# Decoder block with Green-function mixing, decayed attention, cross-attention and gated experts

A Trainium2 kernel in raw Bass, and a series of changes to it. Each change is traced through the code, then its result is given.

The kernel computes its Green-function terms once, then walks 32 sequences in G = 8 groups of four, with one group loop on each engine. Every tensor-engine result of the group loop is a named job in `JOBS`, and job n uses PSUM bank n % 8. Per bank, `full` counts finished fills and `free` counts finished drains: `take` holds the tensor engine until earlier jobs on the bank have been drained, `filled` holds the reader until the job is written, and `drained` holds a consumer until the drained copy is complete. ACT and the vector engine drain the banks, Pool computes the layer-norm scales and the residual and bf16 helper buffers, and SP loads the context and mask and stores the outputs. Group buffers are allocated after the setup scratch has been closed, and `green_ready` marks the end of the Green-function work in that scratch.

## The inputs

The reference program's inputs, by name, type and shape:

~~~text
x: float32 [32, 128, 128]
ctx_1024: float32 [32, 128, 128]
mask_BxS2_ik1: int32 [32, 128]
L0_attn_ln1_g: float32 [128]
L0_attn_ln1_b: float32 [128]
L0_attn_ln2_g: float32 [128]
L0_attn_ln2_b: float32 [128]
L0_attn_ln3_g: float32 [128]
L0_attn_ln3_b: float32 [128]
L0_attn_w_pot: float32 [128, 2]
L0_attn_b_pot: float32 [2]
L0_attn_w_bk: float32 [2, 128]
L0_attn_b_bk: float32 [128]
L0_attn_w_qkv: float32 [128, 1536]
L0_attn_b_qkv: float32 [1536]
L0_attn_w_out: float32 [512, 128]
L0_attn_b_out: float32 [128]
L0_attn_w_ff1: float32 [128, 512]
L0_attn_b_ff1: float32 [512]
L0_attn_w_ff2: float32 [512, 128]
L0_attn_b_ff2: float32 [128]
L0_xattn_Wq: float32 [128, 128]
L0_xattn_bq: float32 [128]
L0_xattn_Wk: float32 [128, 128]
L0_xattn_bk: float32 [128]
L0_xattn_Wv: float32 [128, 128]
L0_xattn_bv: float32 [128]
L0_xattn_Wo: float32 [128, 128]
L0_xattn_bo: float32 [128]
L0_ffn_Wr: float32 [8, 128]
L0_ffn_W1: float32 [8, 512, 128]
L0_ffn_b1: float32 [8, 512]
L0_ffn_W2: float32 [8, 128, 512]
L0_ffn_b2: float32 [8, 128]
~~~

## The kernel

This version passes the check below. Parts that the changes do not touch are left out, as marked.

~~~python
from contextlib import ExitStack
import numpy as np
import concourse.bass as bass
from concourse import mybir
F32 = mybir.dt.float32
BF16 = mybir.dt.bfloat16
I32 = mybir.dt.int32
ALU = mybir.AluOpType
ACT = mybir.ActivationFunctionType
AX = mybir.AxisListType
P = 128
SEQS = 32
T = 4
G = SEQS // T
GT = T * P
HEADS, HD = 8, 64
PAIRS = HEADS // 2
XH, XD = 16, 8
XC = XH // 4
FF = 512
FC = FF // P
EXP = 8
ETA, DT, GAMMA_FLOOR, EPS = 0.1, 0.01, 0.1, 1e-5
XSCALE = XD ** -0.5
MASKED = -100.0
CL = 8
CN = P // CL
FAR = 1.0e5
JOBS = (
# ... lines 30 to 46 left out
NB = 8
BANK = {name: n % NB for n, name in enumerate(JOBS)}
NTH = {name: n // NB for n, name in enumerate(JOBS)}
PER_GROUP = [sum(1 for b in BANK.values() if b == n) for n in range(NB)]
def bass_decoder(nc, A):
    ctx = ExitStack()
    with ctx:
        def sb(name, shape, dt=F32):
            return ctx.enter_context(nc.sbuf_tensor(name, shape, dt))
        def sem(name):
            return ctx.enter_context(nc.semaphore(name))
        bank = [ctx.enter_context(nc.psum_tensor(f"bank{n}", [P, 512], F32)) for n in range(NB)]
# ... lines 59 to 120 left out
        Y = sb("Y", [2 * SEQS, CL + 2, 2, 2, CN])
# ... lines 122 to 124 left out
        C = sb("C", [2 * SEQS, CN, 2, 2, 4])
        Cs = sb("Cs", [2 * SEQS, CN, 16])
        cmax, crec = sb("cmax", [2 * SEQS, CN]), sb("crec", [2 * SEQS, CN])
        S = sb("S", [2 * SEQS, CN + 1, 4])
# ... lines 129 to 131 left out
        Z = sb("Z", [2 * SEQS, CL + 1, 4, CN])
# ... lines 133 to 140 left out
        fold_id = sb("fold_id", [2 * SEQS, SEQS])
        den = sb("den", [P, 2, SEQS])
        ga, gb = sb("ga", [P, SEQS]), sb("gb", [P, SEQS])
        ctx.close()
        ctx = group_ctx
# ... lines 146 to 167 left out
        ctxT = sb("ctxT", [P, GT])
        xa, xab = sb("xa", [P, T, P]), sb("xab", [P, T, P])
        qp, kp = qT, kT
        qp_b, kp_b = sb("qp_b", [P, XC, GT], BF16), sb("kp_b", [P, XC, GT], BF16)
        qm = [sb(f"qm{n}", [P, XC, P]) for n in range(2)]
        cT = [sb(f"cT{n}", [P, XC, P]) for n in range(2)]
        rsum = sb("rsum", [P, T, XH])
        cx = sb("cx", [P, T, XH, XD])
        cxT = sb("cxT", [P, GT])
        xb = sb("xb", [P, T, P])
        top8 = sb("top8", [P, T, 8])
        lg = sb("lg", [P, T, EXP])
        keep = sb("keep", [P, T, EXP])
# ... lines 181 to 187 left out
        out_sb = sb("out_sb", [P, T, P])
        full = [sem(f"bank{n}_full") for n in range(NB)]
        free = [sem(f"bank{n}_drained") for n in range(NB)]
        pre_loaded = sem("pre_loaded")
        x_loaded = [sem(f"x_loaded{q}") for q in range(4)]
        weights_loaded = sem("weights_loaded")
        ctx_loaded = sem("ctx_loaded")
        zseq_loaded = sem("zseq_loaded")
        mask_loaded, maskb_ready = sem("mask_loaded"), sem("maskb_ready")
        out_stored = sem("out_stored")
        pool_const = sem("pool_const")
        wpotg_ready, wpotc_ready = sem("wpotg_ready"), sem("wpotc_ready")
        wmean_mm, potbias_mm, potbias_ready = sem("wmean_mm"), sem("potbias_mm"), sem("potbias_ready")
        lnb_ready = sem("lnb_ready")
        zrow_mm, zrow_copied = sem("zrow_mm"), sem("zrow_copied")
        bn1_ready, mv1_ready, vare1_ready, rstd1_ready = (
            sem("bn1_ready"), sem("mv1_ready"), sem("vare1_ready"), sem("rstd1_ready"))
        zpos_mm, zlink = sem("zpos_mm"), sem("zlink")
        z_ready, zln_ready, gamma_ready = sem("z_ready"), sem("zln_ready"), sem("gamma_ready")
        abs_done, exp_done = sem("abs_done"), sem("exp_done")
        drow_mm, scan_link, frac_ready, den_mm, green_ready = (
            sem("drow_mm"), sem("scan_link"), sem("frac_ready"), sem("den_mm"), sem("green_ready"))
        folded = sem("folded")
        bias_mm, bias_ready = sem("bias_mm"), sem("bias_ready")
        xbk_ready = sem("xbk_ready")
        x1_part = sem("x1_part")
        cumg_ready = sem("cumg_ready")
        sum_ready = sem("sum_ready")
        bn_ready = sem("bn_ready")
        mv_ready = sem("mv_ready")
# ... lines 218 to 221 left out
            sem("x1b_ready"), sem("xf_ready"), sem("xsum_ready"), sem("xab_ready"))
        qpb_ready, kpb_ready = sem("qpb_ready"), sem("kpb_ready")
        negmax_ready = sem("negmax_ready")
        rsum_ready = sem("rsum_ready")
        lsh_ready, lex_ready, gate_link, gate_ready = (
            sem("lsh_ready"), sem("lex_ready"), sem("gate_link"), sem("gate_ready"))
        dve_held, pool_held = sem("dve_held"), sem("pool_held")
        LN2, LN3, LNA, LNB, LNC = range(5)
        NLN = 5 * T
        def take(pe, g, name):
            b = BANK[name]
            pe.wait_ge(free[b], g * PER_GROUP[b] + NTH[name])
            return bank[b]
        def filled(eng, g, name):
            b = BANK[name]
            eng.wait_ge(full[b], g * PER_GROUP[b] + NTH[name] + 1)
            return bank[b]
        def drained(eng, g, name):
            b = BANK[name]
            eng.wait_ge(free[b], g * PER_GROUP[b] + NTH[name] + 1)
        block = ctx.enter_context(nc.Block())
        PRE_LOADS = [
            (xT_all[:, :], A["xT"]), (w_pot[:, :], A["w_pot"]), (b_pot[:, :], A["b_pot"]),
            (ln1_g[:, :], A["ln1_g"]), (ln1_b[:, :], A["ln1_b"]), (ident[:, :], A["ident"]),
            (antid[:, :], A["antid"]), (fold_id[:, :], A["fold_id"]),
        ]
        LOADS = [
# ... lines 249 to 251 left out
            (ln3_g[:, :], A["ln3_g"]), (ln3_b[:, :], A["ln3_b"]),
            (w_bk_bc[:, 0, :], A["w_bk"][0:1, :].broadcast_to([P, P])),
            (w_bk_bc[:, 1, :], A["w_bk"][1:2, :].broadcast_to([P, P])),
            (b_bk_bc[:, :], A["b_bk"].broadcast_to([P, P])),
            (w_qkv[:, :], A["w_qkv"]), (b_qk[:, :], A["b_qk"]), (b_v_row[:, :], A["b_v"]),
            (w_out[:, :, :], A["w_out"]), (b_out_bc[:, :], A["b_out"].broadcast_to([P, P])),
            (w_ff1[:, :], A["w_ff1"]), (b_ff1[:, :], A["b_ff1"]), (w_ff2[:, :, :], A["w_ff2"]),
            (b_ff2_bc[:, :], A["b_ff2"].broadcast_to([P, P])),
            (wq_pad[:, :, :], A["wq_pad"]), (wk_pad[:, :, :], A["wk_pad"]),
            (bq_pad[:, :], A["bq_pad"]), (bk_pad[:, :], A["bk_pad"]),
# ... lines 262 to 267 left out
        def _(sp):
            for dst, src in PRE_LOADS:
                sp.dma_start(dst, src).then_inc(pre_loaded, 16)
            for q in range(4):
                sp.dma_start(x_all[:, 8 * q:8 * q + 8, :],
                             A["x"][:, 8 * q:8 * q + 8, :]).then_inc(x_loaded[q], 16)
            sp.wait_ge(zrow_copied, G)
            for n in range(2):
                sp.dma_start(zpot_seq[SEQS * n:SEQS * n + SEQS, :],
                             zpot_row[n:n + 1, :].rearrange("a (s p) -> a s p", p=P)
                             ).then_inc(zseq_loaded, 16)
            sp.wait_ge(green_ready, 1)
            sp.dma_start(ctxT[:, :], A["ctxT"][:, 0:GT]).then_inc(ctx_loaded, 16)
            sp.dma_start(mask_i[:, :], A["mask"][:, 0:GT]).then_inc(mask_loaded, 16)
            with sp.Fori(0, G - 1) as g:
                filled(sp, g, "cv")
                sp.dma_start(ctxT[:, :], A["ctxT"][:, bass.ds(g * GT + GT, GT)]).then_inc(ctx_loaded, 16)
                sp.dma_start(mask_i[:, :], A["mask"][:, bass.ds(g * GT + GT, GT)]).then_inc(mask_loaded, 16)
                sp.wait_ge(xn_ready, g * NLN + NLN)
                sp.dma_start(A["out"][:, bass.ds(g * T, T), :], out_sb[:, :, :]).then_inc(out_stored, 16)
            sp.wait_ge(xn_ready, G * NLN)
            sp.dma_start(A["out"][:, SEQS - T:SEQS, :], out_sb[:, :, :]).then_inc(out_stored, 16)
            sp.wait_ge(out_stored, 16 * G)
        @block.scalar
        def _(act):
            for dst, src in LOADS:
                act.dma_start(dst, src).then_inc(weights_loaded, 16)
# ... lines 295 to 306 left out
            with act.Fori(0, G) as g:
                def drain(name, dst, func=ACT.Copy, bias=None, scale=1.0, src=None):
                    b = filled(act, g, name)
                    src_ap = b[:, :] if src is None else src(b)
                    kw = {} if bias is None else {"bias": bias}
                    nc.scalar.activation(dst, src_ap, func, scale=scale, **kw).then_inc(
                        free[BANK[name]], 1)
                drain("xh2T", xnT[:, :])
                drain("decay", decay[:, :, :].rearrange("p t n -> p (t n)"), ACT.Exp, scale=-DT)
                for p in range(PAIRS):
                    drain(f"q{p}", qT[:, p, :], ACT.Identity, bias=bg_qk[:, p:p + 1])
                for t in range(T):
                    drain(f"hpv{t}", hebT[t % 2][:, :, :].rearrange("p a n -> p (a n)"))
                drain("cv", vpad[:, :, :, 0:XD].rearrange("p t h d -> p (t h) d"),
                      src=lambda b: b[:, :].rearrange("p (n d) -> p n d", d=XD))
                drain("xh3T", xnT[:, :])
                for c in range(FC):
# ... lines 324 to 340 left out
        def _(pool):
# ... lines 342 to 347 left out
            for n in range(2):
                nc.gpsimd.memset(negmax[n][:, :, :], 0.0).then_inc(pool_const, 1)
            pool.wait_ge(pool_const, 8)
            nc.gpsimd.memset(Y[:, 0, 0, 0, :], 1.0).then_inc(pool_const, 1)
            nc.gpsimd.memset(Y[:, 1, 1, 0, :], 1.0).then_inc(pool_const, 1)
            nc.gpsimd.memset(S[:, 0, 2:3], 1.0).then_inc(pool_const, 1)
            nc.gpsimd.memset(vpad[:, :, :, XD:XD + 1], 1.0).then_inc(pool_const, 1)
            pool.wait_ge(mv1_ready, 1)
            nc.gpsimd.tensor_scalar(rstd1[:, :], mv1[:, :, 1], EPS, None, ALU.add).then_inc(vare1_ready, 1)
            pool.wait_ge(vare1_ready, 1)
            nc.gpsimd.tensor_tensor(rstd1[:, :], rstd1[:, :], minus_half[:, :], ALU.pow
                                    ).then_inc(rstd1_ready, 1)
            pool.wait_ge(weights_loaded, 16 * len(LOADS))
            nc.gpsimd.tensor_copy(ident_b[:, :], ident[:, :]).then_inc(folded, 1)
            nc.gpsimd.tensor_copy(future_b[:, :], future[:, :]).then_inc(folded, 1)
            nc.gpsimd.tensor_copy(pos_only_b[:, :], pos_only[:, :]).then_inc(folded, 1)
            pool.wait_ge(green_ready, 1)
            for q in range(4):
                pool.wait_ge(x_loaded[q], 16)
            with pool.Fori(0, G) as g:
                def ln_scale(stage, t):
                    n = stage * T + t
                    pool.wait_ge(mv_ready, g * NLN + n + 1)
                    pool.sem_inc(pool_held, 1)
                    nc.gpsimd.tensor_scalar(vare[:, t:t + 1], mv[:, t, 1:2], EPS, None, ALU.add
                                            ).then_inc(vare_ready, 1)
                    pool.wait_ge(vare_ready, g * NLN + n + 1)
                    nc.gpsimd.tensor_tensor(rstd[:, t:t + 1], vare[:, t:t + 1], minus_half[:, 0:1],
                                            ALU.pow).then_inc(rstd_ready, 1)
                pool.wait_ge(mask_loaded, g * 16 + 16)
                pool.sem_inc(pool_held, 1)
                nc.gpsimd.tensor_copy(mask_b[:, :], mask_i[:, :]).then_inc(maskb_ready, 1)
                nc.gpsimd.tensor_tensor(
                    xbk[:, :, :], x_all[:, bass.ds(g * T, T), :],
                    b_bk_bc[:, :].unsqueeze(1).broadcast_to([P, T, P]), ALU.add).then_inc(xbk_ready, 1)
                nc.gpsimd.tensor_tensor(
                    cumg[:, :, :], gamma[:, bass.ds(g * T, T)].unsqueeze(2).broadcast_to([P, T, P]),
                    tri[:, :].unsqueeze(1).broadcast_to([P, T, P]), ALU.mult).then_inc(cumg_ready, 1)
                for t in range(T):
                    ln_scale(LN2, t)
                nc.gpsimd.tensor_tensor(
                    x1b[:, :, :], x1[:, :, :],
                    b_out_bc[:, :].unsqueeze(1).broadcast_to([P, T, P]), ALU.add).then_inc(x1b_ready, 1)
                nc.gpsimd.tensor_tensor(
                    xf[:, :, :], x_all[:, bass.ds(g * T, T), :],
                    b_ff2_bc[:, :].unsqueeze(1).broadcast_to([P, T, P]), ALU.add).then_inc(xf_ready, 1)
                for t in range(T):
                    ln_scale(LN3, t)
                for c in range(XC):
                    drained(pool, g, f"kp{c}")
                    pool.sem_inc(pool_held, 1)
                    nc.gpsimd.tensor_copy(kp_b[:, c, :], kp[:, c, :]).then_inc(kpb_ready, 1)
                pool.wait_ge(xf_ready, g + 1)
                nc.gpsimd.tensor_tensor(xsum[:, :, :], xf[:, :, :], x2[:, :, :], ALU.add
                                        ).then_inc(xsum_ready, 1)
                for t in range(T):
                    ln_scale(LNA, t)
                for c in range(XC):
                    drained(pool, g, f"qp{c}")
                    pool.sem_inc(pool_held, 1)
                    nc.gpsimd.tensor_copy(qp_b[:, c, :], qp[:, c, :]).then_inc(qpb_ready, 1)
                nc.gpsimd.tensor_tensor(
                    xab[:, :, :], xa[:, :, :],
                    bo_bc[:, :].unsqueeze(1).broadcast_to([P, T, P]), ALU.add).then_inc(xab_ready, 1)
                for t in range(T):
                    ln_scale(LNB, t)
# ... lines 414 to 416 left out
        def _(dve):
            dve.wait_ge(pre_loaded, 16 * len(PRE_LOADS))
            dve.wait_ge(pool_const, 12)
            nc.vector.tensor_scalar(w_potg[:, :], w_pot[:, :], ln1_g[:, 0:1], None, ALU.mult
                                    ).then_inc(wpotg_ready, 1)
            nc.vector.tensor_scalar(lnb_cols[:, 0, :], ones[:, :], ln1_b[:, 0:1], None, ALU.mult
                                    ).then_inc(lnb_ready, 1)
            dve.wait_ge(wmean_mm, 1)
# ... lines 425 to 439 left out
            nc.vector.tensor_tensor(
                zpot[:, :, :], bank[4][:, 0:2 * SEQS].rearrange("p (a s) -> p a s", a=2),
                rstd1[:, :].unsqueeze(1).broadcast_to([P, 2, SEQS]), ALU.mult).then_inc(zlink, 1)
            dve.wait_ge(zlink, 1)
            nc.vector.tensor_scalar(zpot[:, 1, :], zpot[:, 1, :], pot_bias[:, 1:2], None, ALU.add
                                    ).then_inc(z_ready, 1)
            nc.vector.tensor_scalar(diag[:, 0, :], zpot[:, 0, :], pot_bias[:, 0:1], 2.0, ALU.add,
# ... lines 447 to 454 left out
            dve.wait_ge(zlink, 4)
            nc.vector.tensor_scalar(gamma[:, :], gamma[:, :], GAMMA_FLOOR, None, ALU.add
                                    ).then_inc(gamma_ready, 1)
            links = [0]
            def link(ins):
                links[0] += 1
                ins.then_inc(scan_link, 1)
                dve.wait_ge(scan_link, links[0])
# ... lines 463 to 479 left out
            for out_j in range(2):
                yj = Y[:, CL + out_j, :, :, :]
                for out_r, in_r, part, sign in ((0, 0, 0, 1.0), (0, 1, 1, -1.0), (1, 0, 1, 1.0), (1, 1, 0, 1.0)):
                    link(nc.vector.tensor_scalar(
                        C[:, :, out_j, out_r, in_r:in_r + 3:2].rearrange("p c a -> p a c"),
                        yj[:, :, part, :], sign, None, ALU.mult))
            Cf = C[:, :, :, :, :].rearrange("p c a b n -> p c (a b n)")
            link(nc.vector.tensor_reduce(cmax[:, :], Cf, AX.X, ALU.max, apply_absolute_value=True))
            link(nc.vector.reciprocal(crec[:, :], cmax[:, :]))
            link(nc.vector.tensor_tensor(Cs[:, :, :], Cf, crec[:, :].unsqueeze(2).broadcast_to([rows, CN, 16]),
                                         ALU.mult))
            for c in range(CN - 1):
                link(nc.vector.tensor_tensor(
                    Sp[:, :, :], Cs[:, c, :].rearrange("p (o n) -> p o n", o=4),
                    S[:, c, :].unsqueeze(1).broadcast_to([rows, 4, 4]), ALU.mult))
                link(nc.vector.tensor_reduce(S[:, c + 1, :], Sp[:, :, :], AX.X, ALU.add))
            Sc = S[:, 0:CN, :].rearrange("p c (a b) -> p a b c", a=2)
            link(nc.vector.tensor_copy(Sa[:, :, 0, :], Sc[:, :, 0, :]))
            link(nc.vector.tensor_scalar(Sa[:, :, 1, :], Sc[:, :, 1, :], -1.0, None, ALU.mult))
            link(nc.vector.tensor_copy(Sb[:, :, 0, :], Sc[:, :, 1, :]))
            link(nc.vector.tensor_copy(Sb[:, :, 1, :], Sc[:, :, 0, :]))
            Yf = Y[:, 1:CL + 2, :, :, :].rearrange("p j a b c -> p j (a b c)")
            for Sx, Zx, Px in ((Sa, Z, Pr), (Sb, Zb, Pi)):
                link(nc.vector.tensor_tensor(
                    Zx[:, :, :, :].rearrange("p j n c -> p j (n c)"), Yf,
                    Sx[:, :, :, :].rearrange("p a b c -> p (a b c)").unsqueeze(1).broadcast_to(
                        [rows, CL + 1, 4 * CN]), ALU.mult))
                link(nc.vector.tensor_reduce(Px[:, :, :].rearrange("p c j -> p j c"),
# ... lines 508 to 510 left out
            def v3(buf):
                return buf[:, :].rearrange("p (c j) -> p c j", j=CL)
            link(nc.vector.tensor_tensor(v3(ra), pr0, pr0, ALU.mult))
            link(nc.vector.tensor_tensor(v3(rb), pi0, pi0, ALU.mult))
            link(nc.vector.tensor_tensor(rc[:, :], ra[:, :], rb[:, :], ALU.add))
            link(nc.vector.reciprocal(rd[:, :], rc[:, :]))
            for part, (p0, q0, p1, q1, op) in enumerate(((pr1, pr0, pi1, pi0, ALU.add),
                                                         (pi1, pr0, pr1, pi0, ALU.subtract))):
# ... lines 519 to 522 left out
                link(nc.vector.tensor_tensor(frac[SEQS:rows, part, ::-1], rc[SEQS:rows, :], rd[SEQS:rows, :],
                                             ALU.mult))
            nc.vector.tensor_scalar(neg_id[:, :], ident[0:SEQS, 0:SEQS], -1.0, None, ALU.mult
                                    ).then_inc(frac_ready, 1)
            dve.wait_ge(den_mm, 1)
            link(nc.vector.tensor_copy(den[:, :, :].rearrange("p a s -> p (a s)"), bank[6][:, 0:2 * SEQS]))
            link(nc.vector.tensor_tensor(ga[:, :], den[:, 0, :], den[:, 0, :], ALU.mult))
            link(nc.vector.tensor_tensor(gb[:, :], den[:, 1, :], den[:, 1, :], ALU.mult))
            link(nc.vector.tensor_tensor(ga[:, :], ga[:, :], gb[:, :], ALU.add))
            link(nc.vector.reciprocal(gb[:, :], ga[:, :]))
            link(nc.vector.tensor_tensor(green[:, 0, :], den[:, 0, :], gb[:, :], ALU.mult))
            nc.vector.scalar_tensor_tensor(out=green[:, 1, :], in0=den[:, 1, :], scalar=-1.0,
                                           in1=gb[:, :], op0=ALU.mult, op1=ALU.mult).then_inc(green_ready, 1)
            dve.wait_ge(weights_loaded, 16 * len(LOADS))
            nc.vector.tensor_scalar(w_out[:, :, :], w_out[:, :, :], ETA, None, ALU.mult).then_inc(folded, 1)
            nc.vector.tensor_scalar(wq_pad[:, :, :], wq_pad[:, :, :], XSCALE, None, ALU.mult).then_inc(folded, 1)
            nc.vector.scalar_tensor_tensor(out=bq_pad[:, :], in0=bq_pad[:, :], scalar=XSCALE, in1=q_ones[:, :],
                                           op0=ALU.mult, op1=ALU.add).then_inc(folded, 1)
            nc.vector.tensor_tensor(bk_pad[:, :], bk_pad[:, :], k_ones[:, :], ALU.add).then_inc(folded, 1)
            nc.vector.tensor_scalar(lnb_cols[:, 1, :], ones[:, :], ln2_b[:, 0:1], None, ALU.mult
                                    ).then_inc(lnb_ready, 1)
            nc.vector.tensor_scalar(lnb_cols[:, 2, :], ones[:, :], bv_col[:, 0:1], None, ALU.mult
                                    ).then_inc(lnb_ready, 1)
            dve.wait_ge(bias_mm, 1)
# ... lines 547 to 550 left out
            dve.wait_ge(bias_mm, 3)
            nc.vector.tensor_tensor(bg_ff1[:, :], bank[3][:, 0:FC], b_ff1[:, :], ALU.add).then_inc(bias_ready, 1)
            dve.wait_ge(bias_mm, 4)
            nc.vector.tensor_copy(bo_bc[:, :], bank[4][:, 0:P]).then_inc(bias_ready, 1)
            nc.vector.tensor_scalar(w_qkv[:, :], w_qkv[:, :], ln2_g[:, 0:1], None, ALU.mult).then_inc(folded, 1)
            nc.vector.tensor_scalar(w_ff1[:, :], w_ff1[:, :], ln3_g[:, 0:1], None, ALU.mult).then_inc(folded, 1)
            with dve.Fori(0, G) as g:
                def ln_stats(stage, t, src):
                    n = stage * T + t
                    dve.wait_ge(sum_ready, g * NLN + n + 1)
                    nc.vector.bn_stats(stats[:, t, :], src).then_inc(bn_ready, 1)
                    dve.wait_ge(bn_ready, g * NLN + n + 1)
                    dve.sem_inc(dve_held, 1)
                    nc.vector.bn_aggr(mv[:, t, :], stats[:, t, :]).then_inc(mv_ready, 1)
                def ln_apply(stage, t, src, dst):
                    dve.wait_ge(rstd_ready, g * NLN + stage * T + t + 1)
                    nc.vector.tensor_scalar(dst, src, mv[:, t, 0:1], rstd[:, t:t + 1], ALU.subtract,
                                            ALU.mult).then_inc(xn_ready, 1)
                dve.wait_ge(xbk_ready, g + 1)
                for t in range(T):
                    nc.vector.scalar_tensor_tensor(
                        out=x1[:, t, :], in0=w_bk_bc[:, 0, :], scalar=green[:, 0, bass.ds(g * T + t, 1)],
                        in1=xbk[:, t, :], op0=ALU.mult, op1=ALU.add).then_inc(x1_part, 1)
                for t in range(T):
                    dve.wait_ge(x1_part, g * T + t + 1)
                    nc.vector.scalar_tensor_tensor(
                        out=x1[:, t, :], in0=w_bk_bc[:, 1, :], scalar=green[:, 1, bass.ds(g * T + t, 1)],
                        in1=x1[:, t, :], op0=ALU.mult, op1=ALU.add).then_inc(sum_ready, 1)
                    ln_stats(LN2, t, x1[:, t, :])
                for t in range(T):
                    ln_apply(LN2, t, x1[:, t, :], xn[:, t, :])
                for p in range(PAIRS):
                    b = filled(dve, g, f"k{p}")
                    nc.vector.tensor_scalar(kT[:, p, :], b[:, :], bg_qk[:, PAIRS + p:PAIRS + p + 1], None,
                                            ALU.add).then_inc(free[BANK[f"k{p}"]], 1)
                def values(t):
                    b = filled(dve, g, f"v{t}")
                    nc.vector.tensor_tensor(v_sb[:, t, :], b[:, :], bg_v[:, :], ALU.add
                                            ).then_inc(free[BANK[f"v{t}"]], 1)
                def decayed(t):
                    if t == 0:
                        drained(dve, g, "decay")
                    for r in range(2):
                        b = filled(dve, g, f"at{t}r{r}")
                        nc.vector.tensor_tensor(
                            at[t % 2][:, r, :, :], b[:, :].rearrange("p (a n) -> p a n", a=PAIRS),
                            decay[:, t, :].unsqueeze(1).broadcast_to([P, PAIRS, P]), ALU.mult
                        ).then_inc(free[BANK[f"at{t}r{r}"]], 1)
                def heb_sum(t):
                    if t == 0:
                        dve.wait_ge(x1b_ready, g + 1)
                    b = filled(dve, g, f"wo{t}")
                    nc.vector.tensor_tensor(x2[:, t, :], b[:, 0:P], x1b[:, t, :], ALU.add
                                            ).then_inc(free[BANK[f"wo{t}"]], 1)
                    drained(dve, g, f"wo{t}")
                    dve.sem_inc(sum_ready, 1)
                    ln_stats(LN3, t, x2[:, t, :])
                values(0)
                values(1)
                decayed(0)
                values(2)
                values(3)
# ... lines 613 to 623 left out
                for c in range(XC):
                    b = filled(dve, g, f"kp{c}")
                    nc.vector.tensor_scalar(kp[:, c, :], b[:, :], bk_pad[:, c:c + 1], None, ALU.add
                                            ).then_inc(free[BANK[f"kp{c}"]], 1)
                def residual(stage, name, t, dst, other):
                    b = filled(dve, g, name)
                    nc.vector.tensor_tensor(dst, b[:, 0:P], other, ALU.add).then_inc(free[BANK[name]], 1)
                    drained(dve, g, name)
                    dve.sem_inc(sum_ready, 1)
                    ln_stats(stage, t, dst)
                dve.wait_ge(xsum_ready, g + 1)
                for t in range(T):
                    residual(LNA, f"ff2t{t}", t, x2[:, t, :], xsum[:, t, :])
                for t in range(T):
                    ln_apply(LNA, t, x2[:, t, :], xa[:, t, :])
                def maxima(t):
                    for i in range(4):
                        b = filled(dve, g, f"mx{t}i{i}")
                        nc.vector.tensor_reduce(
                            negmax[t % 2][:, i, 16:16 + XC], b[:, :].rearrange("p (c n) -> p c n", c=XC),
                            AX.X, ALU.max, negate=True).then_inc(free[BANK[f"mx{t}i{i}"]], 1)
                    b = filled(dve, g, f"mT{t}")
                    nc.vector.tensor_tensor(
                        qm[t % 2][:, :, :], b[:, 0:P].unsqueeze(1).broadcast_to([P, XC, P]),
                        qp[:, :, t * P:(t + 1) * P], ALU.add).then_inc(free[BANK[f"mT{t}"]], 1)
                def normalise(t):
                    b = filled(dve, g, f"ctT{t}")
                    heads = b[:, :].rearrange("p (h n) -> p h n", n=32)
                    nc.vector.reciprocal(rsum[:, t, :], heads[:, :, XD]).then_inc(rsum_ready, 1)
                    dve.wait_ge(rsum_ready, g * T + t + 1)
                    nc.vector.tensor_tensor(
                        cx[:, t, :, :], heads[:, :, 0:XD],
                        rsum[:, t, :].unsqueeze(2).broadcast_to([P, XH, XD]), ALU.mult
                    ).then_inc(free[BANK[f"ctT{t}"]], 1)
                maxima(0)
                for t in range(T):
                    if t + 1 < T:
                        maxima(t + 1)
                    normalise(t)
# ... lines 663 to 665 left out
                for t in range(T):
                    ln_apply(LNB, t, x2[:, t, :], xb[:, t, :])
                b = filled(dve, g, "rl")
                nc.vector.tensor_copy(lg[:, :, :].rearrange("p t e -> p (t e)"), b[:, 0:T * EXP]
                                      ).then_inc(free[BANK["rl"]], 1)
                drained(dve, g, "rl")
                dve.sem_inc(dve_held, 1)
                for t in range(T):
                    nc.vector.max(top8[:, t, :], lg[:, t, :]).then_inc(gate_link, 1)
                dve.wait_ge(gate_link, g * 8 + 4)
                nc.vector.tensor_tensor(lsh[:, :, :], lg[:, :, :], top8[:, :, 0:1].broadcast_to([P, T, EXP]),
                                        ALU.subtract).then_inc(lsh_ready, 1)
                nc.vector.tensor_tensor(keep[:, :, :], lg[:, :, :], top8[:, :, 1:2].broadcast_to([P, T, EXP]),
                                        ALU.is_ge).then_inc(gate_link, 1)
                dve.wait_ge(gate_link, g * 8 + 5)
# ... lines 681 to 685 left out
                dve.wait_ge(gate_link, g * 8 + 7)
                nc.vector.reciprocal(wrec[:, :], wsum[:, :]).then_inc(gate_link, 1)
                dve.wait_ge(gate_link, g * 8 + 8)
                nc.vector.tensor_tensor(gate[:, :, :], wraw[:, :, :],
                                        wrec[:, :].unsqueeze(2).broadcast_to([P, T, EXP]), ALU.mult
                                        ).then_inc(gate_ready, 1)
                dve.wait_ge(gate_ready, g + 1)
                b = filled(dve, g, "by")
                nc.vector.tensor_tensor(acc[:, :, :].rearrange("p t n -> p (t n)"), b[:, :],
                                        xb[:, :, :].rearrange("p t n -> p (t n)"), ALU.add
                                        ).then_inc(free[BANK["by"]], 1)
                drained(dve, g, "by")
                for e in range(EXP):
# ... lines 699 to 701 left out
                    for t in range(T):
                        ins = nc.vector.scalar_tensor_tensor(
                            out=acc[:, t, :], in0=b[:, t * P:(t + 1) * P], scalar=gate[:, t, e:e + 1],
                            in1=acc[:, t, :], op0=ALU.mult, op1=ALU.add)
                    ins.then_inc(free[BANK[f"y{e}"]], 1)
                drained(dve, g, f"y{EXP - 1}")
                for t in range(T):
                    dve.sem_inc(sum_ready, 1)
                    ln_stats(LNC, t, acc[:, t, :])
                dve.wait_ge(out_stored, g * 16)
                for t in range(T):
                    ln_apply(LNC, t, acc[:, t, :], out_sb[:, t, :])
        @block.tensor
        def _(pe):
            mm = nc.tensor.matmul
            pe.wait_ge(pre_loaded, 16 * len(PRE_LOADS))
# ... lines 718 to 752 left out
                last = mm(bank[3][:, j:j + 1], w_ff1[:, j * P:(j + 1) * P], ln3_b[:, :], start=True, stop=True)
            last.then_inc(bias_mm, 1)
            mm(bank[4][:, 0:P], lnb_cols[:, 2, :], wo_t[:, :], start=True, stop=False)
            mm(bank[4][:, 0:P], ones[0:1, :], bo_row[:, :], start=False, stop=True).then_inc(bias_mm, 1)
            pe.wait_ge(bias_ready, 4)
            pe.wait_ge(folded, 9)
            with pe.Fori(0, G) as g:
                def done(ins, name):
                    ins.then_inc(full[BANK[name]], 1)
                def turn(name, stage, src):
                    for t in range(T):
                        pe.wait_ge(xn_ready, g * NLN + stage * T + t + 1)
                        if t == 0:
                            b = take(pe, g, name)
                        ins = nc.tensor.transpose(b[:, t * P:(t + 1) * P], src[:, t, :], ident[:, :])
                    done(ins, name)
                def wide(name, lhsT, rhs):
                    b = take(pe, g, name)
                    done(mm(b[:, :], lhsT, rhs, start=True, stop=True), name)
# ... lines 772 to 783 left out
                def tile(t):
                    return slice(t * P, (t + 1) * P)
                def values(t):
                    wide(f"v{t}", xnT[:, tile(t)], w_qkv[:, 2 * FF:3 * FF])
                def scores(t):
                    if t == 0:
                        for p in range(PAIRS):
                            drained(pe, g, f"q{p}")
                            drained(pe, g, f"k{p}")
                    for r in range(2):
                        b = take(pe, g, f"at{t}r{r}")
                        rows = slice(HD * r, HD * r + HD)
                        for p in range(PAIRS):
                            ins = mm(b[:, tile(p)], kT[rows, p, tile(t)], qT[rows, p, tile(t)],
                                     start=True, stop=True)
                        done(ins, f"at{t}r{r}")
                def weigh(t):
                    drained(pe, g, f"v{t}")
                    b = take(pe, g, f"hpv{t}")
                    for r in range(2):
                        drained(pe, g, f"at{t}r{r}")
                        for p in range(PAIRS):
                            h = 2 * p + r
                            ins = mm(b[HD * r:HD * r + HD, tile(p)], v_sb[:, t, h * HD:(h + 1) * HD],
                                     at[t % 2][:, r, p, :], start=True, stop=True)
                    done(ins, f"hpv{t}")
                def heb_out(t):
                    drained(pe, g, f"hpv{t}")
                    b = take(pe, g, f"wo{t}")
                    for p in range(PAIRS):
                        ins = mm(b[:, 0:P], hebT[t % 2][:, p, :], w_out[:, p, :], start=(p == 0),
                                 stop=(p == PAIRS - 1))
                    done(ins, f"wo{t}")
# ... lines 817 to 859 left out
                def max_scores(t):
                    if t == 0:
                        pe.wait_ge(qpb_ready, g * XC + XC)
                        pe.wait_ge(kpb_ready, g * XC + XC)
                    for i in range(4):
                        b = take(pe, g, f"mx{t}i{i}")
                        rows = slice(32 * i, 32 * i + 32)
                        for c in range(XC):
                            ins = mm(b[:, tile(c)], qp_b[rows, c, tile(t)], kp_b[rows, c, tile(t)],
                                     start=True, stop=True)
                        done(ins, f"mx{t}i{i}")
                def turn_max(t):
                    for i in range(4):
                        drained(pe, g, f"mx{t}i{i}")
                    b = take(pe, g, f"mT{t}")
                    done(nc.tensor.transpose(b[:, 0:P], negmax[t % 2][:, :, :].rearrange("p i n -> p (i n)"),
                                             ident[:, :]), f"mT{t}")
                def key_scores(t):
                    drained(pe, g, f"mT{t}")
                    for i in range(4):
                        b = take(pe, g, f"st{t}i{i}")
                        rows = slice(32 * i, 32 * i + 32)
                        for c in range(XC):
                            ins = mm(b[:, tile(c)], kp[rows, c, tile(t)], qm[t % 2][rows, c, :],
                                     start=True, stop=True)
                        done(ins, f"st{t}i{i}")
# ... lines 886 to 933 left out
                def expert_out(e):
                    b = take(pe, g, f"y{e}")
                    for c in range(FC):
                        drained(pe, g, f"h{e}c{c}")
                    for t in range(T):
                        for c in range(FC):
                            ins = mm(b[:, tile(t)], hT[e % 2][:, c, tile(t)], w2_t[:, e, c, :],
                                     start=(c == 0), stop=(c == FC - 1))
                    done(ins, f"y{e}")
# ... lines 943 to 948 left out
def host_layout(inp):
# ... lines 950 to 952 left out
    def quadrants(w):
        src = w.reshape(XC, 4, XD, -1)
        dst = np.zeros((XC, 4, 32, src.shape[-1]), w.dtype)
        dst[:, :, :XD] = src
        return c(dst.reshape(XC, P, -1).transpose(2, 0, 1))
# ... lines 958 to 965 left out
    return {
# ... lines 967 to 977 left out
        "fold_id": c(np.tile(np.eye(SEQS, dtype=np.float32), (2, 1))),
# ... lines 979 to 998 left out
def kernel(**inputs):
    import concourse.bacc as bacc
    from concourse.bass_utils import run_bass_kernel_spmd
    arrays = {"in_" + k: np.ascontiguousarray(v) for k, v in host_layout(inputs).items()}
    nc = bacc.Bacc("TRN2", target_bir_lowering=False, num_devices=1)
    A = {k[3:]: nc.dram_tensor(k, v.shape, mybir.dt.from_np(v.dtype), kind="ExternalInput").ap()
         for k, v in arrays.items()}
    A["out"] = nc.dram_tensor("out", (P, SEQS, P), F32, kind="ExternalOutput").ap()
    bass_decoder(nc, A)
    r = run_bass_kernel_spmd(nc, [arrays], core_ids=[0])
    return np.ascontiguousarray(r.results[0]["out"].transpose(1, 0, 2))
~~~

## The check

Each version is built for the chip and then run in the instruction-level simulator with its race detector on. The run must end, and the outputs must be finite and agree with the reference within bounds. A version can fail by a data race (a PSUM bank conflict among them), a semaphore race, a deadlock, NaN or inf, wrong values, a read of memory that it has not written, or a refusal by the build. The simulator fills memory that was never written with NaN and refuses most reads of bytes that still belong to an earlier tile.

## Change 1, to the kernel above

This one passes the check and is taken as given; a later change starts from it.

~~~diff
--- before.py
+++ after.py
@@ -375,7 +375,6 @@
                     nc.gpsimd.tensor_tensor(rstd[:, t:t + 1], vare[:, t:t + 1], minus_half[:, 0:1],
                                             ALU.pow).then_inc(rstd_ready, 1)
                 pool.wait_ge(mask_loaded, g * 16 + 16)
-                pool.sem_inc(pool_held, 1)
                 nc.gpsimd.tensor_copy(mask_b[:, :], mask_i[:, :]).then_inc(maskb_ready, 1)
                 nc.gpsimd.tensor_tensor(
                     xbk[:, :, :], x_all[:, bass.ds(g * T, T), :],
@@ -395,7 +394,6 @@
                     ln_scale(LN3, t)
                 for c in range(XC):
                     drained(pool, g, f"kp{c}")
-                    pool.sem_inc(pool_held, 1)
                     nc.gpsimd.tensor_copy(kp_b[:, c, :], kp[:, c, :]).then_inc(kpb_ready, 1)
                 pool.wait_ge(xf_ready, g + 1)
                 nc.gpsimd.tensor_tensor(xsum[:, :, :], xf[:, :, :], x2[:, :, :], ALU.add
~~~

## Change 2, on top of change 1

~~~diff
--- before.py
+++ after.py
@@ -171,7 +171,7 @@
         qp_b, kp_b = sb("qp_b", [P, XC, GT], BF16), sb("kp_b", [P, XC, GT], BF16)
         qm = [sb(f"qm{n}", [P, XC, P]) for n in range(2)]
         cT = [sb(f"cT{n}", [P, XC, P]) for n in range(2)]
-        rsum = sb("rsum", [P, T, XH])
+        rsum = sb("rsum", [P, XH])
         cx = sb("cx", [P, T, XH, XD])
         cxT = sb("cxT", [P, GT])
         xb = sb("xb", [P, T, P])
@@ -225,7 +225,7 @@
         rsum_ready = sem("rsum_ready")
         lsh_ready, lex_ready, gate_link, gate_ready = (
             sem("lsh_ready"), sem("lex_ready"), sem("gate_link"), sem("gate_ready"))
-        dve_held, pool_held = sem("dve_held"), sem("pool_held")
+        acc_ready = sem("acc_ready")
         LN2, LN3, LNA, LNB, LNC = range(5)
         NLN = 5 * T
         def take(pe, g, name):
@@ -368,7 +368,6 @@
                 def ln_scale(stage, t):
                     n = stage * T + t
                     pool.wait_ge(mv_ready, g * NLN + n + 1)
-                    pool.sem_inc(pool_held, 1)
                     nc.gpsimd.tensor_scalar(vare[:, t:t + 1], mv[:, t, 1:2], EPS, None, ALU.add
                                             ).then_inc(vare_ready, 1)
                     pool.wait_ge(vare_ready, g * NLN + n + 1)
@@ -402,7 +401,6 @@
                     ln_scale(LNA, t)
                 for c in range(XC):
                     drained(pool, g, f"qp{c}")
-                    pool.sem_inc(pool_held, 1)
                     nc.gpsimd.tensor_copy(qp_b[:, c, :], qp[:, c, :]).then_inc(qpb_ready, 1)
                 nc.gpsimd.tensor_tensor(
                     xab[:, :, :], xa[:, :, :],
@@ -558,7 +556,6 @@
                     dve.wait_ge(sum_ready, g * NLN + n + 1)
                     nc.vector.bn_stats(stats[:, t, :], src).then_inc(bn_ready, 1)
                     dve.wait_ge(bn_ready, g * NLN + n + 1)
-                    dve.sem_inc(dve_held, 1)
                     nc.vector.bn_aggr(mv[:, t, :], stats[:, t, :]).then_inc(mv_ready, 1)
                 def ln_apply(stage, t, src, dst):
                     dve.wait_ge(rstd_ready, g * NLN + stage * T + t + 1)
@@ -601,7 +598,7 @@
                     nc.vector.tensor_tensor(x2[:, t, :], b[:, 0:P], x1b[:, t, :], ALU.add
                                             ).then_inc(free[BANK[f"wo{t}"]], 1)
                     drained(dve, g, f"wo{t}")
-                    dve.sem_inc(sum_ready, 1)
+                    nc.vector.nop().then_inc(sum_ready, 1)
                     ln_stats(LN3, t, x2[:, t, :])
                 values(0)
                 values(1)
@@ -627,7 +624,7 @@
                     b = filled(dve, g, name)
                     nc.vector.tensor_tensor(dst, b[:, 0:P], other, ALU.add).then_inc(free[BANK[name]], 1)
                     drained(dve, g, name)
-                    dve.sem_inc(sum_ready, 1)
+                    nc.vector.nop().then_inc(sum_ready, 1)
                     ln_stats(stage, t, dst)
                 dve.wait_ge(xsum_ready, g + 1)
                 for t in range(T):
@@ -647,11 +644,11 @@
                 def normalise(t):
                     b = filled(dve, g, f"ctT{t}")
                     heads = b[:, :].rearrange("p (h n) -> p h n", n=32)
-                    nc.vector.reciprocal(rsum[:, t, :], heads[:, :, XD]).then_inc(rsum_ready, 1)
+                    nc.vector.reciprocal(rsum[:, :], heads[:, :, XD]).then_inc(rsum_ready, 1)
                     dve.wait_ge(rsum_ready, g * T + t + 1)
                     nc.vector.tensor_tensor(
                         cx[:, t, :, :], heads[:, :, 0:XD],
-                        rsum[:, t, :].unsqueeze(2).broadcast_to([P, XH, XD]), ALU.mult
+                        rsum[:, :].unsqueeze(2).broadcast_to([P, XH, XD]), ALU.mult
                     ).then_inc(free[BANK[f"ctT{t}"]], 1)
                 maxima(0)
                 for t in range(T):
@@ -667,7 +664,6 @@
                 nc.vector.tensor_copy(lg[:, :, :].rearrange("p t e -> p (t e)"), b[:, 0:T * EXP]
                                       ).then_inc(free[BANK["rl"]], 1)
                 drained(dve, g, "rl")
-                dve.sem_inc(dve_held, 1)
                 for t in range(T):
                     nc.vector.max(top8[:, t, :], lg[:, t, :]).then_inc(gate_link, 1)
                 dve.wait_ge(gate_link, g * 8 + 4)
@@ -704,7 +700,7 @@
                     ins.then_inc(free[BANK[f"y{e}"]], 1)
                 drained(dve, g, f"y{EXP - 1}")
                 for t in range(T):
-                    dve.sem_inc(sum_ready, 1)
+                    nc.vector.nop().then_inc(sum_ready, 1)
                     ln_stats(LNC, t, acc[:, t, :])
                 dve.wait_ge(out_stored, g * 16)
                 for t in range(T):
~~~

The change shrinks `rsum` to one slice shared by all `t`, drops `dve_held` and `pool_held`, declares `acc_ready`, and replaces vector-engine increments of `sum_ready` with `nop` instructions that carry them. Two things are to be checked: whether each `reciprocal` overwrites `rsum` only after the previous `normalise` has read it, and whether each `nop` raises `sum_ready` only after the data `bn_stats` reads is complete.

`normalise(t)` writes `rsum` with `reciprocal` and reads it in the product into `cx[:, t, :, :]`. The wait `g * T + t + 1` on `rsum_ready` orders that read after that write. The product's own increment goes to `free[BANK[f"ctT{t}"]]`. All four `t` now share one slice of 16 values. At t = 3 `maxima(t + 1)` is skipped, so the product of t = 2 is followed directly by the `reciprocal` of t = 3. Its only wait, `filled(dve, g, "ctT3")`, counts a tensor-engine fill, and `take` for that job asks for releases on its own bank. In the lines printed, neither waits for the product of t = 2. The Trainium skill's vector-engine page says the flush between two ops is not a data-visibility fence, so queue position does not replace a wait. The overwrite of `rsum` races with the earlier read.

Each `nop` for LN3 and LNA follows `drained` on the job whose drain wrote `x2`. Those for LNC follow `drained(dve, g, f"y{EXP - 1}")`, released by the last product in a strict FIFO queue. `sum_ready` rises on finished data, so this place holds.

Verdict: it fails with a data race.

Result: the version failed with a data race.

~~~text
RaceCondition: Single-core race (core 0)
WRITE(rsum) without proper synchronization with prior op READ(rsum) which is DVE instruction #290, but this WRITE is only synchronized with DVE instructions through #289.
Prior Instruction I-1263 : DVE TensorTensor wait:S[rsum_ready]>=R[DVE_tmp_957] out=[dt.float32@cx_set+256:[[512, 128], [1, 128]]] in=[dt.float32@bank6_set:[[512, 128], [32, 16], [1, 8]], dt.float32@rsum_set:[[16, 128], [1, 16], [0, 8]]] op=AluOpType.mult  update:S[bank6_drained]++1
Current Instruction I-1267 : DVE Reciprocal wait:S[bank4_full]>=R[DVE_tmp_1264] out=[dt.float32@rsum_set:[[16, 128], [1, 16]]] in=[dt.float32@bank4_set+8:[[512, 128], [32, 16]]]  update:S[rsum_ready]++1
~~~

## Change 3, to the kernel above

~~~diff
--- before.py
+++ after.py
@@ -195,6 +195,7 @@
         zseq_loaded = sem("zseq_loaded")
         mask_loaded, maskb_ready = sem("mask_loaded"), sem("maskb_ready")
         out_stored = sem("out_stored")
+        out_free = sem("out_free")
         pool_const = sem("pool_const")
         wpotg_ready, wpotc_ready = sem("wpotg_ready"), sem("wpotc_ready")
         wmean_mm, potbias_mm, potbias_ready = sem("wmean_mm"), sem("potbias_mm"), sem("potbias_ready")
@@ -230,7 +231,7 @@
         NLN = 5 * T
         def take(pe, g, name):
             b = BANK[name]
-            pe.wait_ge(free[b], g * PER_GROUP[b] + NTH[name])
+            pe.wait_ge(free[b], g * PER_GROUP[b] + NTH[name] + 1)
             return bank[b]
         def filled(eng, g, name):
             b = BANK[name]
@@ -285,6 +286,8 @@
                 sp.dma_start(mask_i[:, :], A["mask"][:, bass.ds(g * GT + GT, GT)]).then_inc(mask_loaded, 16)
                 sp.wait_ge(xn_ready, g * NLN + NLN)
                 sp.dma_start(A["out"][:, bass.ds(g * T, T), :], out_sb[:, :, :]).then_inc(out_stored, 16)
+                sp.wait_ge(out_stored, g * 16 + 16)
+                sp.sem_inc(out_free, 1)
             sp.wait_ge(xn_ready, G * NLN)
             sp.dma_start(A["out"][:, SEQS - T:SEQS, :], out_sb[:, :, :]).then_inc(out_stored, 16)
             sp.wait_ge(out_stored, 16 * G)
@@ -554,6 +557,7 @@
             nc.vector.tensor_copy(bo_bc[:, :], bank[4][:, 0:P]).then_inc(bias_ready, 1)
             nc.vector.tensor_scalar(w_qkv[:, :], w_qkv[:, :], ln2_g[:, 0:1], None, ALU.mult).then_inc(folded, 1)
             nc.vector.tensor_scalar(w_ff1[:, :], w_ff1[:, :], ln3_g[:, 0:1], None, ALU.mult).then_inc(folded, 1)
+            dve.sem_inc(out_free, 1)
             with dve.Fori(0, G) as g:
                 def ln_stats(stage, t, src):
                     n = stage * T + t
@@ -708,7 +712,7 @@
                 for t in range(T):
                     dve.sem_inc(sum_ready, 1)
                     ln_stats(LNC, t, acc[:, t, :])
-                dve.wait_ge(out_stored, g * 16)
+                dve.wait_ge(out_free, g + 1)
                 for t in range(T):
                     ln_apply(LNC, t, acc[:, t, :], out_sb[:, t, :])
         @block.tensor
@@ -756,6 +760,8 @@
             mm(bank[4][:, 0:P], ones[0:1, :], bo_row[:, :], start=False, stop=True).then_inc(bias_mm, 1)
             pe.wait_ge(bias_ready, 4)
             pe.wait_ge(folded, 9)
+            for b in range(NB):
+                pe.sem_inc(free[b], 1)
             with pe.Fori(0, G) as g:
                 def done(ins, name):
                     ins.then_inc(full[BANK[name]], 1)
~~~

Each `free[b]` gets one initial increment, `take` waits for one more, `drained` is unchanged, and `out_sb` reuse is gated by a new semaphore `out_free`. Two things are to be checked: whether `drained` returns only after the named job's own drain has completed, and whether `out_free` reaches `g + 1` only after every earlier store from `out_sb` has finished.

For a job with K = `g * PER_GROUP[b] + NTH[name]` earlier jobs on its bank, `take` now waits for K + 1. The initial increment supplies one of these and the K earlier drains the rest, so `take` is balanced. `drained` also waits for K + 1, which the initial increment and the K earlier drains reach without the named job. ACT's `drain("xh2T", xnT[:, :])` signals its write through `free[BANK["xh2T"]]`, and a wait on "xh2T" passes before that copy has run. The tensor engine's projections with `w_qkv` then read `xnT` while ACT is still to write it. In group 0 ACT has not yet filled `xnT`, and no wait separates the read from the write.

The vector engine adds one to `out_free` before its loop. SP adds one per trip, after `sp.wait_ge(out_stored, g * 16 + 16)`. A count of g + 1 therefore means that trips 0 to g - 1 have each seen their store finish. The seven trips bring the count to 8, which is what g = 7 needs. This place holds; the race on `xnT` comes from `drained`.

Verdict: it fails with a data race.

Result: the version failed with a data race.

~~~text
RaceCondition: Single-core race (core 0)
WRITE(xnT) without proper synchronization with prior op READ(xnT) which is PE instruction #51, but this WRITE is only synchronized with PE instructions through #40.
Prior Instruction I-1631 :  PE Matmult wait:S[bank7_drained]>=R[PE_tmp_1626] out=[dt.float32@bank7_set:[[512, 128], [1, 512]]] in=[dt.float32@xnT_set:[[512, 128], [1, 512]], dt.float32@w_qkv_set+768:[[1536, 128], [1, 128]]] start_tensor_calc=True stop_tensor_calc=True tile_size=(128, 128) tile_position=(0, 0)  update:S[bank7_full]++1
Current Instruction I-182 : ACT Activation wait:S[bank0_full]>=R[Activation_tmp_179] out=[dt.float32@xnT_set:[[512, 128], [1, 512]]] in=[dt.float32@bank0_set:[[512, 128], [1, 512]], 0, 1, 0] func=ActivationFunctionType.Copy  update:S[bank0_drained]++1
~~~

## Change 4, to the kernel above

~~~diff
--- before.py
+++ after.py
@@ -238,7 +238,7 @@
             return bank[b]
         def drained(eng, g, name):
             b = BANK[name]
-            eng.wait_ge(free[b], g * PER_GROUP[b] + NTH[name] + 1)
+            eng.wait_ge(free[b], g * PER_GROUP[b] + NTH[name] + 2)
         block = ctx.enter_context(nc.Block())
         PRE_LOADS = [
             (xT_all[:, :], A["xT"]), (w_pot[:, :], A["w_pot"]), (b_pot[:, :], A["b_pot"]),
~~~

The threshold in `drained` rises by one, while `take`, `filled` and the increments of `free` stay as they are. Two things are to be checked: whether every `drained` wait can be met by a release that does not itself depend on the waiting engine going on, and whether the last job of each bank in the final group still gets enough releases for its `drained` waits.

Each job is released once, by the drain that adds one to `free[b]`. For a job with K earlier jobs on its bank, `drained` now asks for K + 2: its own release and that of the next job there. In group 0 `drain("xh2T", xnT[:, :])` is ACT's first drain, and it brings the bank's count to 1. The tensor engine, waiting on "xh2T" before it multiplies `xnT`, asks for 2. `BANK` returns to that bank eight names later, and the tensor engine itself must fill that job, behind this wait.

ACT drains "decay" and then parks in `filled` for "q0". The vector engine parks in `filled` for "k0". Both are projections that the parked tensor engine would have to issue. The tensor engine waits for a second release, and ACT and the vector engine wait for fills, so the circle is closed.

The last job of a bank in group 7 would ask for 7 * `PER_GROUP[b]` + `PER_GROUP[b]` - 1 + 2, one more than the 8 * `PER_GROUP[b]` releases that exist. That shortage is never reached, because group 0 already stops.

Verdict: it deadlocks.

Result: the version deadlocked.

~~~text
DeadlockException: Deadlock detected!
simulate(): machine quiescent with 9 timeline(s) still parked — deadlock:
  Core 0: ACT waits for PE, PE waits for ACT.
  The program has branches, so an instruction said to be still to come may never run.
  Core 0: ACT is stuck at I-180 (Activation, kernel.py:312): bank2_full (Sem102) is 0 and must be >= 1. PE I-1614 (Matmult, kernel.py:771) would add 1, but comes 1 instruction after I-1613, where PE is stuck; 17 more instructions would add to it.
  Core 0: PE is stuck at I-1613 (EventSemaphore, just before kernel.py:771): bank0_drained (Sem108) is 1 and must be >= 2. ACT I-176 (Activation, kernel.py:312) adds 1 on each pass of its loop, and ACT is stuck in that loop at I-180; 17 more instructions would add to it.
[cut]
~~~

## Change 5, to the kernel above

~~~diff
--- before.py
+++ after.py
@@ -195,6 +195,7 @@
         zseq_loaded = sem("zseq_loaded")
         mask_loaded, maskb_ready = sem("mask_loaded"), sem("maskb_ready")
         out_stored = sem("out_stored")
+        out_free = sem("out_free")
         pool_const = sem("pool_const")
         wpotg_ready, wpotc_ready = sem("wpotg_ready"), sem("wpotc_ready")
         wmean_mm, potbias_mm, potbias_ready = sem("wmean_mm"), sem("potbias_mm"), sem("potbias_ready")
@@ -238,7 +239,7 @@
             return bank[b]
         def drained(eng, g, name):
             b = BANK[name]
-            eng.wait_ge(free[b], g * PER_GROUP[b] + NTH[name] + 1)
+            eng.wait_ge(free[b], g * PER_GROUP[b] + NTH[name] + 2)
         block = ctx.enter_context(nc.Block())
         PRE_LOADS = [
             (xT_all[:, :], A["xT"]), (w_pot[:, :], A["w_pot"]), (b_pot[:, :], A["b_pot"]),
@@ -285,6 +286,8 @@
                 sp.dma_start(mask_i[:, :], A["mask"][:, bass.ds(g * GT + GT, GT)]).then_inc(mask_loaded, 16)
                 sp.wait_ge(xn_ready, g * NLN + NLN)
                 sp.dma_start(A["out"][:, bass.ds(g * T, T), :], out_sb[:, :, :]).then_inc(out_stored, 16)
+                sp.wait_ge(out_stored, g * 16 + 16)
+                sp.sem_inc(out_free, 1)
             sp.wait_ge(xn_ready, G * NLN)
             sp.dma_start(A["out"][:, SEQS - T:SEQS, :], out_sb[:, :, :]).then_inc(out_stored, 16)
             sp.wait_ge(out_stored, 16 * G)
@@ -554,6 +557,7 @@
             nc.vector.tensor_copy(bo_bc[:, :], bank[4][:, 0:P]).then_inc(bias_ready, 1)
             nc.vector.tensor_scalar(w_qkv[:, :], w_qkv[:, :], ln2_g[:, 0:1], None, ALU.mult).then_inc(folded, 1)
             nc.vector.tensor_scalar(w_ff1[:, :], w_ff1[:, :], ln3_g[:, 0:1], None, ALU.mult).then_inc(folded, 1)
+            dve.sem_inc(out_free, 1)
             with dve.Fori(0, G) as g:
                 def ln_stats(stage, t, src):
                     n = stage * T + t
@@ -708,7 +712,7 @@
                 for t in range(T):
                     dve.sem_inc(sum_ready, 1)
                     ln_stats(LNC, t, acc[:, t, :])
-                dve.wait_ge(out_stored, g * 16)
+                dve.wait_ge(out_free, g + 1)
                 for t in range(T):
                     ln_apply(LNC, t, acc[:, t, :], out_sb[:, t, :])
         @block.tensor
@@ -756,6 +760,8 @@
             mm(bank[4][:, 0:P], ones[0:1, :], bo_row[:, :], start=False, stop=True).then_inc(bias_mm, 1)
             pe.wait_ge(bias_ready, 4)
             pe.wait_ge(folded, 9)
+            for b in range(NB):
+                pe.sem_inc(free[b], 1)
             with pe.Fori(0, G) as g:
                 def done(ins, name):
                     ins.then_inc(full[BANK[name]], 1)
~~~

Each `free[b]` gets one initial increment, `drained` waits for one more, `take` is unchanged, and `out_sb` reuse is gated by a new semaphore `out_free`. Two things are to be checked: whether `take` hands over a bank only after its previous job has been read out, and whether `out_free` reaches `g + 1` only after every earlier store from `out_sb` has finished.

With K earlier jobs on a bank, `drained` now waits for K + 2, which the initial increment, the K earlier drains and the job's own drain supply; it is balanced. `take` still waits for K, which the initial increment and only K - 1 drains reach. ACT's `drain("decay", ...)` reads its bank with an Exp over all 512 columns, and its release is the count that the bank's next job, eight names later, should wait for. In group 0 the initial increment stands in for that release. The tensor engine's matmul into the bank can run while ACT is still reading "decay". The Trainium skill's PSUM page states that two engines on one bank and quadrant at once collide, and that a colliding read mostly returns wrong data.

`out_free` starts with one increment by the vector engine. SP adds one per trip, after waiting for `g * 16 + 16` on `out_stored`. A count of g + 1 therefore needs trips 0 to g - 1 to have seen their stores finish. This place holds; the unordered write to the bank of "decay" breaks the version.

Verdict: it fails with a data race.

Result: the version failed with a data race.

~~~text
PsumBankConflict: PSUM bank conflict (core 0): Activation READ(bank1) and the earlier PE WRITE(bank1) both use PSUM bank 1, partitions 0-31, and nothing orders them: the earlier instruction is PE instruction #53 and engine Activation is only synchronized with PE instructions through #45. Two engines may not access one 2048-byte PSUM bank within the same 32-partition quadrant at the same time, reads included and whether or not their bytes overlap (here partitions 0-127 on PE and 0-127 on Activation): the bank is one single-ported RAM per partition and the hardware does not arbitrate. On trn2 the NEFF runs to completion and NRT reports TRAINIUM_NC_ERROR_TYPE_PSUM_COLLISION (NRT_EXEC_COMPLETED_WITH_ERR, code 1004), a colliding read can return corrupted data and a colliding Activation or DVE write is mostly dropped; measured for every pairing of a PE write, an Activation read or write and a DVE read or write in one block, clean across quadrants and across banks. Order the two with a semaphore wait, or put them on different banks. (neuron-cc's scheduler fences such pairs, in a pass concourse does not run; Tile serializes the accesses to each PSUM bank.)
[cut]
~~~
